# Local attention stage: reordered head and window projections, with their waits revised

A Trainium2 kernel in raw Bass, reviewed for correctness before it was run.

## The reference

~~~python
import numpy as np
import jax
import jax.numpy as jnp
def _softmax(x, axis=-1):
    return jax.nn.softmax(x, axis=axis)
def _gelu(x):
    return jax.nn.gelu(x, approximate=True)
def _silu(x):
    return jax.nn.silu(x)
def _sigmoid(x):
    return jax.nn.sigmoid(x)
def _layernorm(x, axis=-1, eps=1e-05):
    m = jnp.mean(x, axis=axis, keepdims=True)
    v = jnp.var(x, axis=axis, keepdims=True)
    return (x - m) / jnp.sqrt(v + eps)
def _scatter_add(tgt, idx, src, axis=0):
    return tgt.at[idx].add(src)
def _segment_sum(src, seg, n):
    return jax.ops.segment_sum(src, seg, n)
kernel_name = 'mk_macaron_d2_jaxref_r8_dd94d2'
def setup_inputs(seed: int=0):
    np.random.seed(seed)
    _w = jnp.asarray
    def _L0_attn_setup():
        import jax, jax.numpy as jnp
        import numpy as np
        B, L, D = (2, 256, 128)
        H, HD = (16, 64)
        LD = 32
        key = jax.random.key(seed)
        ks = jax.random.split(key, 6)
        s = lambda fan_in: 1.0 / np.sqrt(fan_in)
        x_bld = jax.random.normal(ks[0], (B, L, D), dtype=jnp.float32)
        Wq = jax.random.normal(ks[1], (D, H, HD), dtype=jnp.float32) * s(D)
        Wkv_down = jax.random.normal(ks[2], (D, LD), dtype=jnp.float32) * s(D)
        Wk_up = jax.random.normal(ks[3], (LD, H, HD), dtype=jnp.float32) * s(LD)
        Wv_up = jax.random.normal(ks[4], (LD, H, HD), dtype=jnp.float32) * s(LD)
        Wout = jax.random.normal(ks[5], (H, HD, D), dtype=jnp.float32) * s(H * HD)
        return {'x_bld': x_bld, 'Wq': Wq, 'Wkv_down': Wkv_down, 'Wk_up': Wk_up, 'Wv_up': Wv_up, 'Wout': Wout}
    _L0_attn_in = _L0_attn_setup()
    def _L0_ffn_setup():
        import jax, jax.numpy as jnp
        import numpy as np
        THRESHOLD = 0.1
        key = jax.random.key(seed)
        k1, k2, k3 = jax.random.split(key, 3)
        B, S, D, E = (4, 512, 128, 8)
        inputs = jax.random.normal(k1, (B, S, D), dtype=jnp.float32)
        gate_w = jax.random.normal(k2, (D, E), dtype=jnp.float32) * 0.02
        gate_b = jnp.zeros((E,), dtype=jnp.float32)
        expert_w = jax.random.normal(k3, (E, D, D), dtype=jnp.float32) * 0.02
        expert_b = jnp.zeros((E, D), dtype=jnp.float32)
        return {'inputs': inputs, 'gate_w': gate_w, 'gate_b': gate_b, 'expert_w': expert_w, 'expert_b': expert_b}
    _L0_ffn_in = _L0_ffn_setup()
    def _L1_attn_setup():
        import jax, jax.numpy as jnp
        import numpy as np
        HEADS = 16
        DIM_HEAD = 64
        HEIGHT = 16
        KERNEL = 5
        DILATION = 1
        ALPHA = 32 ** 2
        def stable_softmax(t, axis=-1, alpha=ALPHA):
            t = t / alpha
            t = t - jax.lax.stop_gradient(jnp.max(t, axis=axis, keepdims=True))
            return jax.nn.softmax(t * alpha, axis=axis)
        key = jax.random.key(seed)
        ks = jax.random.split(key, 5)
        b, n, dim = (4, 4097, 128)
        inner = HEADS * DIM_HEAD
        x = jax.random.normal(ks[0], (b, n, dim), dtype=jnp.float32)
        w_qkv = jax.random.normal(ks[1], (dim, 3 * inner), dtype=jnp.float32) * dim ** (-0.5)
        w_out = jax.random.normal(ks[2], (inner, dim), dtype=jnp.float32) * inner ** (-0.5)
        b_out = jax.random.normal(ks[3], (dim,), dtype=jnp.float32) * 0.02
        w_th = jax.random.normal(ks[4], (HEADS, HEADS), dtype=jnp.float32) * HEADS ** (-0.5)
        return {'x': x, 'w_qkv': w_qkv, 'w_out': w_out, 'b_out': b_out, 'w_th': w_th}
    _L1_attn_in = _L1_attn_setup()
    def _L1_ffn_setup():
        import jax, jax.numpy as jnp
        import numpy as np
        IN_DIM, OUT_DIM, N_PROTO, RANK = (128, 128, 32, 16)
        key = jax.random.key(seed)
        ks = jax.random.split(key, 5)
        x = jax.random.normal(ks[0], (2, 512, IN_DIM), dtype=jnp.float32)
        prototypes = jax.random.normal(ks[1], (N_PROTO, IN_DIM), dtype=jnp.float32) * 0.02
        B = jax.random.normal(ks[2], (N_PROTO, RANK, IN_DIM), dtype=jnp.float32) * 0.02
        A = jax.random.normal(ks[3], (N_PROTO, OUT_DIM, RANK), dtype=jnp.float32) * 0.02
        bias = jnp.zeros((N_PROTO, OUT_DIM), dtype=jnp.float32)
        temp = jnp.asarray(1.0, dtype=jnp.float32)
        return {'x': x, 'prototypes': prototypes, 'B': B, 'A': A, 'bias': bias, 'temp': temp}
    _L1_ffn_in = _L1_ffn_setup()
    _d = {'L0_attn_x_bld': _L0_attn_in['x_bld'], 'L0_attn_Wq': _L0_attn_in['Wq'], 'L0_attn_Wkv_down': _L0_attn_in['Wkv_down'], 'L0_attn_Wk_up': _L0_attn_in['Wk_up'], 'L0_attn_Wv_up': _L0_attn_in['Wv_up'], 'L0_attn_Wout': _L0_attn_in['Wout'], 'L0_ffn_gate_w': _L0_ffn_in['gate_w'], 'L0_ffn_gate_b': _L0_ffn_in['gate_b'], 'L0_ffn_expert_w': _L0_ffn_in['expert_w'], 'L0_ffn_expert_b': _L0_ffn_in['expert_b'], 'L1_attn_w_qkv': _L1_attn_in['w_qkv'], 'L1_attn_w_out': _L1_attn_in['w_out'], 'L1_attn_b_out': _L1_attn_in['b_out'], 'L1_attn_w_th': _L1_attn_in['w_th'], 'L1_ffn_prototypes': _L1_ffn_in['prototypes'], 'L1_ffn_B': _L1_ffn_in['B'], 'L1_ffn_A': _L1_ffn_in['A'], 'L1_ffn_bias': _L1_ffn_in['bias'], 'L1_ffn_temp': _L1_ffn_in['temp']}
    _x0 = _d['L0_attn_x_bld']
    _d['L0_attn_x_bld'] = jax.random.normal(jax.random.fold_in(jax.random.key(seed), 1), (16, 512, 128), dtype=_x0.dtype)
    del _x0
    return _d
def reference(L0_attn_x_bld, L0_attn_Wq, L0_attn_Wkv_down, L0_attn_Wk_up, L0_attn_Wv_up, L0_attn_Wout, L0_ffn_gate_w, L0_ffn_gate_b, L0_ffn_expert_w, L0_ffn_expert_b, L1_attn_w_qkv, L1_attn_w_out, L1_attn_b_out, L1_attn_w_th, L1_ffn_prototypes, L1_ffn_B, L1_ffn_A, L1_ffn_bias, L1_ffn_temp):
    def _L0_attn_ref(x_bld, Wq, Wkv_down, Wk_up, Wv_up, Wout):
        import jax, jax.numpy as jnp
        import numpy as np
        B, L, D = (2, 256, 128)
        H, HD = (16, 64)
        LD = 32
        q_blhd = jnp.einsum('bld,dhk->blhk', x_bld, Wq)
        latent_bll = jnp.einsum('bld,dc->blc', x_bld, Wkv_down)
        k_blhd = jnp.einsum('blc,chk->blhk', latent_bll, Wk_up)
        v_blhd = jnp.einsum('blc,chk->blhk', latent_bll, Wv_up)
        attn = jnp.einsum('bqhd,bkhd->bhqk', q_blhd, k_blhd) / jnp.sqrt(jnp.asarray(HD, dtype=x_bld.dtype))
        l = x_bld.shape[1]
        mask = (jnp.arange(l)[None, :] <= jnp.arange(l)[:, None])[None, None]
        neg_inf = jnp.finfo(attn.dtype).min
        attn = jax.nn.softmax(jnp.where(mask, attn, neg_inf), axis=-1)
        y_blhd = jnp.einsum('bhqk,bkhd->bqhd', attn, v_blhd)
        return jnp.einsum('bqhd,hdo->bqo', y_blhd, Wout)
    def _L0_ffn_ref(inputs, gate_w, gate_b, expert_w, expert_b):
        import jax, jax.numpy as jnp
        import numpy as np
        THRESHOLD = 0.1
        d = inputs.shape[-1]
        x = inputs.reshape(-1, d)
        gate_logits = jax.nn.softmax(x @ gate_w + gate_b, axis=-1)
        selected = (gate_logits >= THRESHOLD).astype(x.dtype)
        weights = gate_logits * selected
        wsum = jnp.sum(weights, axis=-1, keepdims=True)
        weights = weights / jnp.where(wsum == 0, jnp.ones_like(wsum), wsum)
        E = expert_w.shape[0]
        out = jnp.zeros((x.shape[0], expert_w.shape[-1]), dtype=x.dtype)
        for e in range(E):
            out = out + weights[:, e:e + 1] * (x @ expert_w[e] + expert_b[e])
        return out.reshape(*inputs.shape[:-1], out.shape[-1])
    def _L1_attn_ref(x, w_qkv, w_out, b_out, w_th):
        import jax, jax.numpy as jnp
        import numpy as np
        HEADS = 16
        DIM_HEAD = 64
        HEIGHT = 16
        KERNEL = 5
        DILATION = 1
        ALPHA = 32 ** 2
        def stable_softmax(t, axis=-1, alpha=ALPHA):
            t = t / alpha
            t = t - jax.lax.stop_gradient(jnp.max(t, axis=axis, keepdims=True))
            return jax.nn.softmax(t * alpha, axis=axis)
        b, n, dim = x.shape
        h, d = (HEADS, DIM_HEAD)
        height, K, dil = (HEIGHT, KERNEL, DILATION)
        pad = dil * (K - 1) // 2
        scale = d ** (-0.5)
        kernel_numel = K * height
        seq_pad = -(n - 1) % height
        xp = jnp.pad(x, ((0, 0), (0, seq_pad), (0, 0))) if seq_pad > 0 else x
        qkv = xp @ w_qkv
        q, k, v = jnp.split(qkv, 3, axis=-1)
        if n == 1:
            return v @ w_out + b_out
        out_bos = v[:, :1]
        def to_heads(t):
            return t.reshape(b, -1, h, d).transpose(0, 2, 1, 3)
        q, k, v = map(to_heads, (q, k, v))
        q = q * scale
        k_bos, k = (k[:, :, 0], k[:, :, 1:])
        v_bos, v = (v[:, :, 0], v[:, :, 1:])
        q = q[:, :, 1:]
        X = q.shape[2] // height
        k = k.reshape(b, h, X, height, d)
        v = v.reshape(b, h, X, height, d)
        kp = jnp.pad(k, ((0, 0), (0, 0), (pad, pad), (0, 0), (0, 0)))
        vp = jnp.pad(v, ((0, 0), (0, 0), (pad, pad), (0, 0), (0, 0)))
        idx = jnp.arange(X)[:, None] + jnp.arange(K)[None, :] * dil
        kw = kp[:, :, idx].reshape(b, h, X, kernel_numel, d)
        vw = vp[:, :, idx].reshape(b, h, X, kernel_numel, d)
        kb = jnp.broadcast_to(k_bos[:, :, None, None, :], (b, h, X, 1, d))
        vb = jnp.broadcast_to(v_bos[:, :, None, None, :], (b, h, X, 1, d))
        kw = jnp.concatenate([kb, kw], axis=3)
        vw = jnp.concatenate([vb, vw], axis=3)
        qw = q.reshape(b, h, X, height, d)
        sim = jnp.einsum('bhnid,bhnjd->bhnij', qw, kw)
        seq_len = X * height
        q_range = jnp.arange(seq_len).reshape(X, height)
        k_range = jnp.pad(jnp.arange(seq_len).reshape(X, height), ((pad, pad), (0, 0)), constant_values=seq_len)
        kr = k_range[idx].reshape(X, kernel_numel)
        mask = q_range[:, :, None] < kr[:, None, :]
        mask = jnp.pad(mask, ((0, 0), (0, 0), (1, 0)), constant_values=False)
        mask_value = -jnp.finfo(sim.dtype).max
        sim = jnp.where(mask[None, None], mask_value, sim)
        attn = stable_softmax(sim, axis=-1)
        attn = jnp.einsum('gh,bhnij->bgnij', w_th, attn)
        out = jnp.einsum('bhnij,bhnjd->bhnid', attn, vw)
        out = out.transpose(0, 2, 3, 1, 4).reshape(b, X * height, h * d)
        out = jnp.concatenate([out_bos, out], axis=1)
        return (out @ w_out + b_out)[:, :n]
    def _L1_ffn_ref(x, prototypes, B, A, bias, temp):
        import jax, jax.numpy as jnp
        import numpy as np
        IN_DIM, OUT_DIM, N_PROTO, RANK = (128, 128, 32, 16)
        lead = x.shape[:-1]
        xf = x.reshape(-1, IN_DIM)
        x2 = jnp.sum(xf * xf, axis=1, keepdims=True)
        p2 = jnp.sum(prototypes * prototypes, axis=1)
        d2 = x2 + p2[None, :] - 2.0 * (xf @ prototypes.T)
        dists = jnp.sqrt(jnp.maximum(d2, 0.0))
        t = jnp.maximum(jnp.abs(temp), 0.1)
        w = jax.nn.softmax(-dists / t, axis=1)
        topw, topi = jax.lax.top_k(w, 2)
        topw = topw / jnp.sum(topw, axis=1, keepdims=True)
        out = jnp.zeros((xf.shape[0], OUT_DIM), dtype=xf.dtype)
        for tslot in range(2):
            idx = topi[:, tslot]
            wt = topw[:, tslot:tslot + 1]
            h = jnp.einsum('nri,ni->nr', B[idx], xf)
            y = jnp.einsum('nor,nr->no', A[idx], h) + bias[idx]
            out = out + wt * y
        return out.reshape(*lead, OUT_DIM)
    x = L0_attn_x_bld
    x = x + 0.5 * _L0_ffn_ref(_layernorm(x, axis=-1), L0_ffn_gate_w, L0_ffn_gate_b, L0_ffn_expert_w, L0_ffn_expert_b)
    x = x + _L0_attn_ref(_layernorm(x, axis=-1), L0_attn_Wq, L0_attn_Wkv_down, L0_attn_Wk_up, L0_attn_Wv_up, L0_attn_Wout)
    x = x + 0.5 * _L0_ffn_ref(_layernorm(x, axis=-1), L0_ffn_gate_w, L0_ffn_gate_b, L0_ffn_expert_w, L0_ffn_expert_b)
    x = x + 0.5 * _L1_ffn_ref(_layernorm(x, axis=-1), L1_ffn_prototypes, L1_ffn_B, L1_ffn_A, L1_ffn_bias, L1_ffn_temp)
    x = x + _L1_attn_ref(_layernorm(x, axis=-1), L1_attn_w_qkv, L1_attn_w_out, L1_attn_b_out, L1_attn_w_th)
    x = x + 0.5 * _L1_ffn_ref(_layernorm(x, axis=-1), L1_ffn_prototypes, L1_ffn_B, L1_ffn_A, L1_ffn_bias, L1_ffn_temp)
    return x
_drawn_inputs = setup_inputs
def setup_inputs(seed=0):
    import zlib
    import numpy as np
    out = dict(_drawn_inputs(seed))
    spreads = {'L0_ffn_gate_b': (0.0, 0.1), 'L0_ffn_expert_b': (0.0, 0.1), 'L1_ffn_bias': (0.0, 0.1)}
    factors = {'L1_attn_b_out': 2.836, 'L1_ffn_B': 4.76, 'L1_ffn_A': 4.748}
    for name, (base, spread) in spreads.items():
        noise = np.random.default_rng([zlib.crc32(name.encode()), seed]).standard_normal(out[name].shape)
        drawn = base * np.exp(spread * noise) if base else spread * noise
        out[name] = jnp.asarray(drawn.astype(out[name].dtype))
    for name, factor in factors.items():
        out[name] = (out[name] * factor).astype(out[name].dtype)
    return out
~~~

## The kernel before

This version passed the check below.

Parts that the change does not touch are left out, as marked.

~~~python
import concourse.bass as bass
from concourse import mybir
from contextlib import ExitStack
F32 = mybir.dt.float32
BF16 = mybir.dt.bfloat16
F32R = mybir.dt.float32r
ALU = mybir.AluOpType
ACT = mybir.ActivationFunctionType
AX = mybir.AxisListType
P = 128
NB, L, D = 16, 512, 128
NT = L // P
H, HD = 16, 64
HG = 4
NE = 8
LD = 32
NPROTO, RANK = 32, 16
NR = NPROTO * RANK
QW = 32
NW = L // QW
KW = 65
EPS = 1e-5
GATE_MIN = 0.1
MASKED = -1e30
BIG = 1e30
# ... lines 26 to 28 left out
class Count:
    def __init__(self, m, name, per=1, free=0):
        self.sem, self.per, self.base = m.semaphore(name), per, free
# ... lines 32 to 46 left out
class Norm:
    def __init__(self, nc, m, tag, xnT, psT):
        self.nc, self.m, self.xnT, self.psT = nc, m, xnT, psT
        self.bn = Count(m, tag + "_bn_partials")
# ... lines 51 to 98 left out
    def act(self, eng, b, parity):
        eng.wait_ge(self.tr.sem, self.tr.at(b))
        self.nc.scalar.copy(self.xnT(parity), self.psT[:, 0:L]).then_inc(self.out.sem, 1)
def both_parities(eng, body):
    with eng.Fori(0, NB // 2) as i:
        for parity in range(2):
            body(i * 2 + parity, parity)
def moe_stage(nc, m, tag):
# ... lines 107 to 116 left out
    with ctx:
        sb = lambda n, s: ctx.enter_context(nc.sbuf_tensor(f"{tag}_{n}", s, F32))
# ... lines 119 to 131 left out
        w_zero = m.semaphore(f"{tag}_w_zeroed")
# ... lines 133 to 241 left out
        def _(act):
# ... lines 243 to 248 left out
            def body(b, par):
# ... lines 250 to 260 left out
                act.wait_ge(wt_ps.sem, wt_ps.at(b))
                nc.scalar.copy(wT[:, :], psW[:, 256:384]).then_inc(wt_sb.sem, 1)
                norm.act(act, b + 1, 1 - par)
                tile(1)
# ... lines 265 to 269 left out
        def _(pe):
# ... lines 271 to 280 left out
            def body(b, par):
# ... lines 282 to 290 left out
                nc.tensor.transpose(psW[:, 256:384], w[:, par, :, :].rearrange("p k e -> p (k e)"),
                                    m.ident[:, :]).then_inc(wt_ps.sem, 1)
                norm.pe(pe, b + 1)
                tile(1)
# ... lines 295 to 302 left out
def proto_stage(nc, m, tag):
# ... lines 304 to 312 left out
    with ctx:
        sb = lambda n, s: ctx.enter_context(nc.sbuf_tensor(f"{tag}_{n}", s, F32))
# ... lines 315 to 331 left out
        psH, psHT = m.ps[3:5], m.ps[5:7]
        norm = Norm(nc, m, tag, lambda par: xnT[:, par, :], psT)
        block = ctx.enter_context(nc.Block())
        @block.gpsimd
# ... lines 336 to 439 left out
        def _(act):
# ... lines 441 to 453 left out
            def body(b, par):
                def copy_back(k):
                    act.wait_ge(ht.sem, ht.at(b, k + 1))
                    nc.scalar.copy(hwT[:, :, k * P:(k + 1) * P],
                                   psHT[k % 2][:, :].rearrange("p (c t) -> p c t", t=P)).then_inc(ht_sb.sem, 1)
                squares(b + 1)
                norm.act(act, b + 1, 1 - par)
                act.wait_ge(wt_ps.sem, wt_ps.at(b))
                nc.scalar.copy(wT[:, :], psW[:, 256:384]).then_inc(wt_sb.sem, 1)
                copy_back(0)
                copy_back(1)
# ... lines 465 to 467 left out
                act.wait_ge(up.sem, up.at(b))
                nc.scalar.copy(upT[:, :], psU[:, :]).then_inc(up_sb.sem, 1)
            both_parities(act, body)
        @block.tensor
        def _(pe):
            def crosses(b, par):
                pe.wait_ge(norm.out.sem, norm.out.at(b))
                pe.wait_ge(wt_sb.sem, wt_sb.before(b))
                for k in range(NT):
                    last = nc.tensor.matmul(psD[:, k * NPROTO:(k + 1) * NPROTO], xnT[:, par, k * P:(k + 1) * P],
                                            m.protoT[:, :], start=True, stop=True)
                last.then_inc(cross.sem, 1)
            norm.pe(pe, 0, True)
            crosses(0, 0)
            def body(b, par):
                def down(k):
                    if k >= 2:
                        pe.wait_ge(hw_done.sem, hw_done.at(b, k - 1))
                    else:
                        pe.wait_ge(hw_done.sem, hw_done.before(b))
                    nc.tensor.matmul(psH[k % 2][:, :], xnT[:, par, k * P:(k + 1) * P],
                                     m.BT[:, :, :].rearrange("p c r -> p (c r)"), start=True, stop=True).then_inc(h.sem, 1)
                def turn(k):
# ... lines 491 to 496 left out
                    for q in range(NR // P):
                        last = nc.tensor.transpose(psHT[k % 2][:, q * P:(q + 1) * P], flat[:, q * P:(q + 1) * P],
                                                   m.ident[:, :])
                    last.then_inc(ht.sem, 1)
                down(0)
                norm.pe(pe, b + 1)
                down(1)
                pe.wait_ge(w_done.sem, w_done.at(b))
                nc.tensor.transpose(psW[:, 256:384], w[:, :, :].rearrange("p k n -> p (k n)"), m.ident[:, :]).then_inc(wt_ps.sem, 1)
                turn(0)
                crosses(b + 1, 1 - par)
# ... lines 508 to 522 left out
                for k in range(NT):
                    last = nc.tensor.transpose(psU[:, k * P:(k + 1) * P], upT[:, k * P:(k + 1) * P], m.ident[:, :])
                last.then_inc(o.sem, 1)
            both_parities(pe, body)
def latent_stage(nc, m, tag):
    NQ, NG = NT, H // HG
    NU = NQ * NG
    NPJ = H + 2
    LEAD = 3
    units = [(u // NG, u % NG) for u in range(NU)]
    c = lambda name, per=1, free=0: Count(m, f"{tag}_{name}", per, free)
    proj, high, low = c("projections", NPJ), c("high_halves", NPJ - 1), c("projections_done", NPJ)
    scores, mx, exp, inv = c("scores", 2 * NU), c("row_maxima", 2 * NU), c("probabilities", 2 * NU, 1), c("row_sums_inverted", NU)
    normed, turned = c("probabilities_normed", NU), c("probabilities_transposed", sum(q + 1 for q, _ in units), 1)
    z, z_sb, o, added = c("z", NU), c("z_copied", NU, 1), c("attended", NQ), c("x_added", NQ, 1)
    def by_dve(qb, k):
        return k >= 2 or (qb in (1, 2) and k == 1)
    all_jobs = [(u, k) for u, (qb, _) in enumerate(units) for k in range(qb + 1)]
    back = {True: c("pT_copied_dve", sum(by_dve(units[u][0], k) for u, k in all_jobs), 1),
            False: c("pT_copied_act", sum(not by_dve(units[u][0], k) for u, k in all_jobs), 1)}
    def copies(dve, n):
        return sum(by_dve(units[u][0], k) == dve for u, k in all_jobs[:n])
    def jobs_before(u):
        return sum(qb + 1 for qb, _ in units[:u])
    projections_of = {s: [s - LEAD] if s < NU - 1 else [2 * s - NU - 2, 2 * s - NU - 1] for s in range(LEAD, NU + 2)}
    assert [n for s in sorted(projections_of) for n in projections_of[s]] == list(range(NPJ))
    def unit_of(b, par, s):
        return (b, par, s) if s < NU else (b + 1, 1 - par, s - NU)
    ctx = ExitStack()
    with ctx:
        sb = lambda n, s, dt=F32: ctx.enter_context(nc.sbuf_tensor(f"{tag}_{n}", s, dt))
        xnT = sb("xnT", [P, 2, L])
        qS = sb("q_stack", [P, 2, H, L], F32R)
        latS = sb("latent_stack", [P, 2, L], F32R)
# ... lines 557 to 563 left out
        psS = m.psS[:, :].rearrange("p (h t) -> p h t", t=L)
        psP, psZ, psO, psJ = m.ps[4:6], m.ps[6][:, 0:P], m.ps[6][:, P:2 * P], m.ps[7]
        norm = Norm(nc, m, tag, lambda par: xnT[:, par, :], psJ)
        block = ctx.enter_context(nc.Block())
        @block.gpsimd
# ... lines 569 to 586 left out
        def _(dve):
            def lower(b, par, n):
                if n == 1:
                    dve.wait_ge(proj.sem, proj.at(b, n + 1))
                    nc.vector.tensor_copy(lat[:, par, :, :], psJ[:, 0:NT * LD].rearrange("p (k c) -> p k c", c=LD)).then_inc(low.sem, 1)
                    return
                dve.wait_ge(high.sem, high.at(b, max(n, 1)))
                stack, rows = (qS[:, par, n - 2, :], [(2 * LD, 4 * LD)]) if n else (latS[:, par, :], [(LD, 2 * LD), (3 * LD, P)])
# ... lines 595 to 636 left out
            norm.dve_apply(dve, 1)
            for n in range(NPJ):
                lower(0, 0, n)
            for s in range(LEAD):
# ... lines 641 to 650 left out
        def _(act):
            def raise_(b, par, n):
                if n != 1:
                    act.wait_ge(proj.sem, proj.at(b, n + 1))
                    nc.scalar.copy(qS[:, par, n - 2, :] if n else latS[:, par, :], psJ[:, :]).then_inc(high.sem, 1)
            def exponents(b, u, pair, first):
                n = (units[u][0] + 1) * P
# ... lines 658 to 668 left out
            def copy_back(b, u):
                for k in range(units[u][0] + 1):
                    if not by_dve(units[u][0], k):
                        n = jobs_before(u) + k
                        act.wait_ge(turned.sem, turned.at(b, n + 1))
                        nc.scalar.copy(pT[:, u % 2, k, :], psP[n % 2][:, :]).then_inc(back[False].sem, 1)
            def copy_z(b, u):
                qb, g = units[u]
                act.wait_ge(z.sem, z.at(b, u + 1))
                nc.scalar.copy(zT[:, qb % 2, g, :], psZ).then_inc(z_sb.sem, 1)
            def step(b, par, s, first=False):
                b_, _, u = unit_of(b, par, s)
# ... lines 681 to 697 left out
            norm.act(act, 0, 0)
            for n in range(NPJ):
                raise_(0, 0, n)
            norm.act(act, 1, 1)
# ... lines 702 to 709 left out
        def _(pe):
            def project(b, par, n):
# ... lines 712 to 715 left out
                if n == 1:
                    for k in range(NT):
                        last = nc.tensor.matmul(psJ[:, k * LD:(k + 1) * LD], xnT[:, par, k * P:(k + 1) * P],
                                                m.Wdown[:, 0:LD], start=True, stop=True)
                    last.then_inc(proj.sem, 1)
                else:
                    w = m.Wqk0[:, n - 2, :] if n else m.Wdown[:, :]
                    nc.tensor.matmul(psJ[:, :], w, xnT[:, par, :], start=True, stop=True).then_inc(proj.sem, 1)
            def score(b, par, u, first):
                qb, g = units[u]
# ... lines 726 to 741 left out
            def turn(b, u, blocks):
                pe.wait_ge(normed.sem, normed.at(b, u + 1))
                for k in blocks:
# ... lines 745 to 751 left out
                    for j in range(HG):
                        last = nc.tensor.transpose(psP[n % 2][:, j * P:(j + 1) * P], p[:, u % 4, j, k * P:(k + 1) * P],
                                                   m.ident[:, :])
                    last.then_inc(turned.sem, 1)
            def attend(b, par, u):
# ... lines 757 to 768 left out
                for k in range(qb + 1):
                    for j in range(HG):
                        last = nc.tensor.matmul(psZ[j * LD:(j + 1) * LD, :], lat[:, par, k, :],
                                                pT[:, u % 2, k, j * P:(j + 1) * P], start=(k == 0), stop=(k == qb))
                last.then_inc(z.sem, 1)
            def project_out(b, qb):
                pe.wait_ge(z_sb.sem, z_sb.at(b, NG * (qb + 1)))
                for g in range(NG):
                    last = nc.tensor.matmul(psO, zT[:, qb % 2, g, :], m.Wvo0[:, g, :], start=(g == 0), stop=(g == NG - 1))
                last.then_inc(o.sem, 1)
            def step(b, par, s, first=False):
                b_, par_, u = unit_of(b, par, s)
                score(b_, par_, u, first)
                if s >= 3:
                    b_, par_, u = unit_of(b, par, s - 3)
                    attend(b_, par_, u)
                if s >= 2:
                    b_, _, u = unit_of(b, par, s - 2)
                    turn(b_, u, range(min(units[u][0] + 1, 2)))
                jobs = projections_of.get(s, [])
                for n in jobs[:1]:
                    project(b + 1, 1 - par, n)
                if s >= 2:
                    turn(b_, u, range(2, units[u][0] + 1))
                for n in jobs[1:]:
                    project(b + 1, 1 - par, n)
                if s >= 6 and (s - 6) % NG == 0:
                    project_out(b, (s - 6) // NG)
            pe.sem_inc(turned.sem, 1)
            norm.pe(pe, 0, True)
            for n in range(NPJ):
                project(0, 0, n)
            pe.wait_ge(low.sem, low.at(0))
            norm.pe(pe, 1)
            for s in range(LEAD):
                step(0, 0, s, True)
            def body(b, par):
                for s in range(LEAD, LEAD + NU):
                    step(b, par, s)
                pe.wait_ge(low.sem, low.at(b + 1))
                norm.pe(pe, b + 2)
            both_parities(pe, body)
def local_stage(nc, m, tag):
    NBK, WB = L // P, P // QW
    NG = H // HG
    NPJ = H + NBK
    head_of = {n: n - n // (HG + 1) for n in range(NPJ) if n % (HG + 1) != HG}
    c = lambda name, per=1, free=0: Count(m, f"{tag}_{name}", per, free)
    scores, mx, exp, inv = c("scores", H), c("row_maxima", H), c("probabilities", H), c("row_sums_inverted", H)
    normed, turned = c("probabilities_normed", H), c("probabilities_transposed", H)
    back_act, back_dve = c("pT_copied_act", H // 2), c("pT_copied_dve", H // 2)
    proj, proj_act, proj_dve = c("projections", NPJ), c("projections_copied_act", NPJ // 2), c("projections_copied_dve", NPJ // 2)
    keys = c("windows_copied")
    z, z_act, z_dve = c("z", NW), c("z_copied_act", NW // 2), c("z_copied_dve", NW // 2)
    first, o, o_sb, oT, added = c("first_token"), c("attended"), c("attended_copied"), c("attended_transposed"), c("x_added", 1, 1)
    cleared = m.semaphore(f"{tag}_margins_cleared")
    ctx = ExitStack()
    with ctx:
        sb = lambda n, s: ctx.enter_context(nc.sbuf_tensor(f"{tag}_{n}", s, F32))
        xnT = sb("xnT", [P, 2, QW + L])
        kwin = sb("kwin", [P, 2, NW, KW])
        xwin = sb("xwin", [KW, 2, NW, D])
        qT = sb("qT", [P, H, L])
        p = sb("p", [P, 2, H, KW])
        pT = sb("pT", [KW, 2, H, P])
        zT = sb("zT", [P, H, L])
        ot = sb("ot", [P, L])
        nmax = sb("nmax", [P, 2, H])
        rsum = sb("rsum", [P, 2, H])
        rinv = sb("rinv", [P, 2, H])
        psS, psP, psZ = m.ps[0:4], m.ps[4:6], m.ps[6:8]
        norm = Norm(nc, m, tag, lambda par: xnT[:, par, QW - 1:QW - 1 + L], psZ[1])
        block = ctx.enter_context(nc.Block())
        @block.gpsimd
        def _(pool):
            def normalise(b, bk):
                for g in range(NG):
                    pg = p[:, bk % 2, g * HG:(g + 1) * HG, :]
                    pool.wait_ge(inv.sem, inv.at(b, bk * NG + g + 1))
                    nc.gpsimd.tensor_tensor(pg, pg, bc(rinv[:, bk % 2, g * HG:(g + 1) * HG], 2, KW), ALU.mult).then_inc(normed.sem, 1)
            norm.pool_rstd(pool, 0)
            normalise(0, 0)
            def body(b, par):
                for bk in range(1, NBK):
                    normalise(b, bk)
                    if bk == 1:
                        norm.pool_rstd(pool, b + 1)
                normalise(b + 1, 0)
            both_parities(pool, body)
        def copy_projection(copy, b, par, n):
            if n in head_of:
                return copy(qT[:, head_of[n], :], psZ[n % 2][:, :])
            w = n // (HG + 1) * WB
            return copy(xwin[:, par, w:w + WB, :], psZ[n % 2][0:KW, :].rearrange("k (w d) -> k w d", d=D))
        @block.vector
        def _(dve):
            dve.sem_inc(added.sem, 1)
            nc.vector.memset(xnT[:, :, :], 0.0).then_inc(cleared, 1)
            def windows(b, par):
                dve.wait_ge(norm.out.sem, norm.out.at(b))
                nc.vector.tensor_copy(kwin[:, par, :, 0:QW], xnT[:, par, 0:L].rearrange("p (w k) -> p w k", k=QW))
                nc.vector.tensor_copy(kwin[:, par, :, QW:2 * QW], xnT[:, par, QW:QW + L].rearrange("p (w k) -> p w k", k=QW))
                nc.vector.tensor_copy(kwin[:, par, :, 2 * QW:KW], bc(xnT[:, par, QW - 1:QW], 1, NW)).then_inc(keys.sem, 1)
            def projection(b, par, n):
                dve.wait_ge(proj.sem, proj.at(b, n + 1))
                copy_projection(nc.vector.tensor_copy, b, par, n).then_inc(proj_dve.sem, 1)
            def maximum(b, u):
                bk, g = divmod(u, NG)
                dve.wait_ge(scores.sem, scores.at(b, u + 1))
                nc.vector.tensor_reduce(nmax[:, bk % 2, g * HG:(g + 1) * HG],
                                        psS[g][:, 0:HG * KW].rearrange("p (h k) -> p h k", k=KW),
                                        AX.X, ALU.max, negate=True).then_inc(mx.sem, 1)
            def invert(b, u):
                bk, g = divmod(u, NG)
                dve.wait_ge(exp.sem, exp.at(b, u + 1))
                hs = slice(g * HG, (g + 1) * HG)
                nc.vector.reciprocal(rinv[:, bk % 2, hs], rsum[:, bk % 2, hs]).then_inc(inv.sem, 1)
            def copy_z(b, n):
                dve.wait_ge(z.sem, z.at(b, n + 1))
                nc.vector.tensor_copy(zT[:, :, n * QW:(n + 1) * QW], psZ[1][:, :].rearrange("p (h q) -> p h q", q=QW)).then_inc(z_dve.sem, 1)
            def copy_back(b, u):
                bk, g = divmod(u, NG)
                dve.wait_ge(turned.sem, turned.at(b, u + 1))
                nc.vector.tensor_copy(pT[:, bk % 2, g * HG:(g + 1) * HG, :],
                                      psP[1][0:KW, :].rearrange("k (h q) -> k h q", q=P)).then_inc(back_dve.sem, 1)
            norm.dve_stats(dve, 0)
            norm.dve_apply(dve, 0, True)
            windows(0, 0)
            for n in range(1, NPJ, 2):
                projection(0, 0, n)
            for g in range(NG):
                maximum(0, g)
                if g:
                    invert(0, g - 1)
            invert(0, 3)
            copy_back(0, 1)
            copy_back(0, 3)
            def body(b, par):
                for bk in range(1, NBK):
                    u, w = bk * NG, (bk - 1) * WB
                    maximum(b, u)
                    if bk > 1:
# ... lines 911 to 927 left out
                copy_back(b, H - 1)
                for n in range(3, NPJ, 2):
                    projection(b + 1, 1 - par, n)
                maximum(b + 1, 0)
# ... lines 932 to 943 left out
                xb = m.x[:, bass.ds(b * NT, NT), :]
                nc.vector.tensor_tensor(xb, xb, psZ[1][:, :].rearrange("p (k o) -> p k o", o=D), ALU.add).then_inc(added.sem, 1)
            both_parities(dve, body)
        @block.scalar
        def _(act):
            def projection(b, par, n):
                act.wait_ge(proj.sem, proj.at(b, n + 1))
                copy_projection(nc.scalar.copy, b, par, n).then_inc(proj_act.sem, 1)
            def exponents(b, u):
                bk, g = divmod(u, NG)
# ... lines 954 to 959 left out
            def copy_z(b, n):
                act.wait_ge(z.sem, z.at(b, n + 1))
                nc.scalar.copy(zT[:, :, n * QW:(n + 1) * QW], psZ[0][:, :].rearrange("p (h q) -> p h q", q=QW)).then_inc(z_act.sem, 1)
            def copy_back(b, u):
                bk, g = divmod(u, NG)
                act.wait_ge(turned.sem, turned.at(b, u + 1))
                nc.scalar.copy(pT[:, bk % 2, g * HG:(g + 1) * HG, :],
                               psP[0][0:KW, :].rearrange("k (h q) -> k h q", q=P)).then_inc(back_act.sem, 1)
            act.wait_ge(cleared, 1)
            norm.act(act, 0, 0)
            for n in range(0, NPJ, 2):
                projection(0, 0, n)
            for g in range(NG):
                exponents(0, g)
            copy_back(0, 0)
            copy_back(0, 2)
            def body(b, par):
                for bk in range(1, NBK):
                    u, w = bk * NG, (bk - 1) * WB
                    exponents(b, u)
                    if bk == NBK - 1:
                        norm.act(act, b + 1, 1 - par)
                    exponents(b, u + 1)
                    copy_z(b, w)
                    exponents(b, u + 2)
                    exponents(b, u + 3)
                    copy_back(b, u)
                    copy_z(b, w + 2)
                    copy_back(b, u + 2)
                for n in range(0, NPJ, 2):
                    projection(b + 1, 1 - par, n)
                exponents(b + 1, 0)
                copy_z(b, NW - 4)
                exponents(b + 1, 1)
                exponents(b + 1, 2)
                copy_z(b, NW - 2)
                exponents(b + 1, 3)
                copy_back(b + 1, 0)
                act.wait_ge(first.sem, first.at(b))
                nc.scalar.activation(ot[:, 0:1], psZ[0][:, 0:1], ACT.Identity, bias=m.b_out[:, 0:1])
                act.wait_ge(o.sem, o.at(b))
                nc.scalar.activation(ot[:, 1:L], psZ[1][:, 0:L - 1], ACT.Identity, bias=m.b_out[:, 0:1]).then_inc(o_sb.sem, 1)
                copy_back(b + 1, 2)
            both_parities(act, body)
        @block.tensor
        def _(pe):
            def project(b, par, n):
                if n >= 2:
                    copied = (proj_act, proj_dve)[n % 2]
                    pe.wait_ge(copied.sem, copied.at(b, n // 2))
                if n in head_of:
                    last = nc.tensor.matmul(psZ[n % 2][:, :], m.Wqk1[:, head_of[n], :], xnT[:, par, QW:QW + L], start=True, stop=True)
                else:
                    pe.wait_ge(keys.sem, keys.at(b))
                    for j in range(WB):
                        last = nc.tensor.transpose(psZ[n % 2][0:KW, j * D:(j + 1) * D],
                                                   kwin[:, par, n // (HG + 1) * WB + j, :], m.ident[:, :])
                last.then_inc(proj.sem, 1)
            def score(b, par, u, first_block=False):
                bk, g = divmod(u, NG)
                if not first_block:
                    pe.wait_ge(exp.sem, exp.at(b, u - NG + 1))
                if u == NG - 1:
                    pe.wait_ge(proj_act.sem, proj_act.at(b))
                    pe.wait_ge(proj_dve.sem, proj_dve.at(b))
                out = psS[g]
                nc.tensor.matmul(out[:, 0:HG * KW], m.identb[:, :],
                                 m.window[:, min(bk, 1), :, :].rearrange("p h k -> p (h k)"),
                                 start=True, stop=False, skip_group_check=True)
                for i in range(HG):
                    for j in range(WB):
                        q = bk * P + j * QW
                        last = nc.tensor.matmul(out[j * QW:(j + 1) * QW, i * KW:(i + 1) * KW],
                                                qT[:, g * HG + i, q:q + QW], kwin[:, par, bk * WB + j, :],
                                                start=False, stop=(i == HG - 1), skip_group_check=True)
                last.then_inc(scores.sem, 1)
            def turn(b, u):
                bk, g = divmod(u, NG)
                if u >= 2:
                    back = (back_act, back_dve)[u % 2]
                    pe.wait_ge(back.sem, back.at(b, u // 2))
                pe.wait_ge(normed.sem, normed.at(b, u + 1))
                for i in range(HG):
                    last = nc.tensor.transpose(psP[u % 2][0:KW, i * P:(i + 1) * P], p[:, bk % 2, g * HG + i, :],
                                               m.ident[:, :])
                last.then_inc(turned.sem, 1)
            def attend(b, par, n):
                bk, j = divmod(n, WB)
                if j == 0:
                    pe.wait_ge(back_act.sem, back_act.at(b, (bk + 1) * NG // 2))
                    pe.wait_ge(back_dve.sem, back_dve.at(b, (bk + 1) * NG // 2))
                if n == 1:
                    pe.wait_ge(added.sem, added.before(b))
                elif n == 9:
                    pe.wait_ge(norm.out.sem, norm.out.at(b + 1))
                elif n in (12, 13):
                    copied = (proj_act, proj_dve)[n % 2]
                    pe.wait_ge(copied.sem, copied.at(b + 1))
                elif n >= 2:
                    copied = (z_act, z_dve)[n % 2]
                    pe.wait_ge(copied.sem, copied.at(b, n // 2))
                nc.tensor.matmul(psZ[n % 2][:, :], xwin[:, par, n, :], pT[:, bk % 2, :, j * QW:(j + 1) * QW],
                                 start=True, stop=True).then_inc(z.sem, 1)
            norm.pe(pe, 0, True)
            pe.wait_ge(norm.out.sem, norm.out.at(0))
            for n in range(NPJ):
                project(0, 0, n)
            pe.wait_ge(proj_act.sem, proj_act.at(0))
            pe.wait_ge(proj_dve.sem, proj_dve.at(0))
            for g in range(NG):
                score(0, 0, g, True)
            for g in range(NG):
                turn(0, g)
            def body(b, par):
                for bk in range(1, NBK):
                    u, w = bk * NG, (bk - 1) * WB
                    score(b, par, u)
                    if bk > 1:
                        turn(b, u - 1)
                    if bk == NBK - 1:
                        pe.wait_ge(z_dve.sem, z_dve.at(b, 4))
                        norm.pe(pe, b + 1)
# ... lines 1082 to 1096 left out
                turn(b, H - 1)
                for n in range(2, NPJ):
                    project(b + 1, 1 - par, n)
                for g in range(NG):
                    score(b + 1, 1 - par, g)
                    attend(b, par, NW - WB + g)
                pe.wait_ge(back_act.sem, back_act.at(b))
                pe.wait_ge(back_dve.sem, back_dve.at(b))
                turn(b + 1, 0)
                turn(b + 1, 1)
                pe.wait_ge(z_act.sem, z_act.at(b))
                nc.tensor.matmul(psZ[0][:, 0:2], m.M_first[:, :], xnT[:, par, QW - 1:QW + 1], start=True, stop=True).then_inc(first.sem, 1)
                pe.wait_ge(z_dve.sem, z_dve.at(b))
                for h in range(H):
                    last = nc.tensor.matmul(psZ[1][:, :], m.M1[:, h, :], zT[:, h, :], start=(h == 0), stop=(h == H - 1))
                last.then_inc(o.sem, 1)
                turn(b + 1, 2)
                turn(b + 1, 3)
                pe.wait_ge(o_sb.sem, o_sb.at(b))
                for k in range(NT):
                    last = nc.tensor.transpose(psZ[1][:, k * D:(k + 1) * D], ot[:, k * P:(k + 1) * P], m.ident[:, :])
                last.then_inc(oT.sem, 1)
            both_parities(pe, body)
def program(nc, x_in, Wq0, Wkv_down, Wk_up, Wv_up, Wout0, gate_w, gate_b, expert_w, expert_b,
            w_qkv, w_out, b_out, w_th, prototypes, Bf, Af, bias1, temp, out):
    ctx = ExitStack()
    with ctx:
        class m:
            in_stage = []
            @classmethod
            def semaphore(cls, name):
                cls.in_stage.append(nc.alloc_semaphore(name))
                return cls.in_stage[-1]
            @classmethod
            def end_stage(cls):
# ... lines 1132 to 1134 left out
        sb = lambda n, s, dt=F32: ctx.enter_context(nc.sbuf_tensor(n, s, dt))
        m.x = sb("x_res", [P, (NB + 2) * NT, D])
        m.ident = sb("ident", [P, P])
        m.neg_half = sb("neg_half", [P, NT])
        m.xn = sb("xn", [P, NT, D])
# ... lines 1140 to 1160 left out
        m.Wdown = sb("Wdown", [P, HG * LD])
        m.Wqk1 = sb("Wqk1", [P, H, D])
        m.M1 = sb("M1", [P, H, D])
        m.M_first = sb("M_first", [P, D])
# ... lines 1165 to 1168 left out
        m.psS = ctx.enter_context(nc.psum_tensor("banks0to3", [P, 4 * 512], F32))
        m.ps = [m.psS[:, i * 512:(i + 1) * 512] for i in range(4)]
        m.ps += [ctx.enter_context(nc.psum_tensor(f"bank{i}", [P, 512], F32))[:, :] for i in range(4, 8)]
# ... lines 1172 to 1178 left out
        stored = nc.alloc_semaphore("stored")
# ... lines 1180 to 1185 left out
def prep_stage(nc, m, a):
    def sem(name):
        return m.semaphore("prep_" + name)
# ... lines 1189 to 1194 left out
    NC = H // 2
    ctx = ExitStack()
    with ctx:
        sb = lambda n, s, dt=F32: ctx.enter_context(nc.sbuf_tensor("prep_" + n, s, dt))
# ... lines 1199 to 1267 left out
        def _(pool):
            for tile, value in ((m.ident[:, :], 0.0), (m.neg_half[:, :], -0.5), (m.eps[:, :], EPS),
                                (m.half[:, :, :], 0.5), (ones[:, :], 1.0), (m.x[:, NB * NT:, :], 0.0)):
                nc.gpsimd.memset(tile, value).then_inc(filled, 1)
# ... lines 1272 to 1275 left out
            pool.wait_ge(filled, 6)
            nc.gpsimd.affine_select(out=m.ident[:, :], in_=m.ident[:, :], compare_op=ALU.not_equal, fill=1.0,
                                    base=0, pattern=[[-1, P]], channel_multiplier=1).then_inc(ident_ready, 1)
            pool.wait_ge(ident_ready, 1)
            pool.wait_ge(masks0, 2)
            nc.gpsimd.affine_select(out=causal[:, :], in_=causal[:, :], compare_op=ALU.is_ge, fill=MASKED,
                                    base=0, pattern=[[-1, P]], channel_multiplier=1).then_inc(masks1, 1)
            for j in range(P // QW):
                q = slice(j * QW, (j + 1) * QW)
                pool.wait_ge(masks1, 1 + 2 * j)
                own = window[q, :, :, QW:2 * QW].rearrange("p a h k -> p (a h) k")
                nc.gpsimd.affine_select(out=own, in_=own, compare_op=ALU.is_ge, fill=MASKED,
                                        base=0, pattern=[[0, 2 * HG], [-1, QW]], channel_multiplier=1).then_inc(masks1, 1)
                pool.wait_ge(masks1, 2 + 2 * j)
                top = window[q, :, :, 0:16].rearrange("p a h k -> p (a h) k")
                nc.gpsimd.affine_select(out=top, in_=top, compare_op=ALU.is_ge, fill=MASKED,
                                        base=15, pattern=[[0, 2 * HG], [0, 16]], channel_multiplier=-1).then_inc(masks1, 1)
            pool.wait_ge(masks1, 1 + 2 * (P // QW))
            nc.gpsimd.memset(window[0:QW, 0, :, 0:QW], MASKED).then_inc(masks2, 1)
            nc.gpsimd.iota(back[:, :], pattern=[[-1, NPROTO]], base=NPROTO, channel_multiplier=0).then_inc(masks2, 1)
            pool.wait_ge(masks2, 2)
            pool.wait_ge(ident_ready, 1)
            nc.gpsimd.tensor_copy(m.causal[:, :], causal[:, :]).then_inc(masks_ready, 1)
            nc.gpsimd.tensor_copy(m.window[:, :, :, :], window[:, :, :, :]).then_inc(masks_ready, 1)
            nc.gpsimd.tensor_copy(m.identb[:, :], m.ident[:, :]).then_inc(masks_ready, 1)
            nc.gpsimd.tensor_copy(m.rank_back[:, :], back[:, :]).then_inc(masks_ready, 1)
        @block.vector
# ... lines 1303 to 1319 left out
        def _(act):
            for n, (dst, srcs) in enumerate(groups):
# ... lines 1322 to 1324 left out
                if len(dst.shape) == 3:
                    src = src.rearrange("p (c n) -> p c n", c=len(srcs))
                nc.scalar.copy(dst, src).then_inc(copied, 1)
            Wqk1 = m.Wqk1[:, :, :].rearrange("p (q c s) n -> p q c s n", s=2, c=4)
            Wqk0 = m.Wqk0[:, :, :].rearrange("p (c s) (r n) -> p c s r n", s=2, n=LD)
            act.wait_ge(products, 8)
            for s in range(2):
                for q in range(2):
                    nc.scalar.mul(Wqk1[:, q, :, s, :], m.ps[2 * s + q][:, :].rearrange("p (c n) -> p c n", c=4), HD ** -0.5)
                for r in range(HG):
                    nc.scalar.mul(Wqk0[:, :, s, r, :], m.ps[4 + s][:, 0:NC * LD].rearrange("p (c n) -> p c n", c=NC), HD ** -0.5)
            for j in range(HG):
                q = slice(j * LD, (j + 1) * LD)
                last = nc.scalar.copy(m.Wvo0[q, :, :], m.ps[6 + j % 2][q, :].rearrange("p (g o) -> p g o", o=D))
            last.then_inc(products_copied, 1)
            act.wait_ge(folded, 1)
            for j in range(4):
                nc.scalar.copy(m.M1[:, j * 4:(j + 1) * 4, :], m.ps[j][:, :].rearrange("p (h o) -> p h o", o=D))
            nc.scalar.copy(m.M_first[:, :], m.ps[4][:, 0:D])
            nc.scalar.copy(m.proto_sq[:, :], m.ps[5][:, 0:NPROTO])
        @block.tensor
        def _(pe):
            pe.wait_ge(loaded, 16 * m.n_loads)
            pe.wait_ge(ident_ready, 1)
            for n, (dst, srcs) in enumerate(groups):
# ... lines 1350 to 1352 left out
                for j, src in enumerate(srcs):
                    last = nc.tensor.transpose(m.ps[n % 8][:, j * rows:(j + 1) * rows], src, m.ident[0:rows, 0:rows])
                last.then_inc(turned, 1)
            pe.wait_ge(copied, len(groups))
# ... lines 1357 to 1387 left out
_INS = ['L0_attn_x_bld', 'L0_attn_Wq', 'L0_attn_Wkv_down', 'L0_attn_Wk_up', 'L0_attn_Wv_up', 'L0_attn_Wout',
        'L0_ffn_gate_w', 'L0_ffn_gate_b', 'L0_ffn_expert_w', 'L0_ffn_expert_b', 'L1_attn_w_qkv', 'L1_attn_w_out',
        'L1_attn_b_out', 'L1_attn_w_th', 'L1_ffn_prototypes', 'L1_ffn_B', 'L1_ffn_A', 'L1_ffn_bias', 'L1_ffn_temp']
def kernel(**inputs):
# ... lines 1392 to 1397 left out
    for name in _INS:
# ... lines 1399 to 1402 left out
        args.append(nc.dram_tensor(f"in_{name}", a.shape, _mybir.dt.from_np(a.dtype), kind="ExternalInput").ap())
    out = nc.dram_tensor("out", (NB, L, D), F32, kind="ExternalOutput").ap()
    program(nc, *args, out)
    r = _run(nc, [arrays], core_ids=[0])
    return r.results[0]["out"]
~~~

## The change

The twenty projection jobs per sequence in `local_stage` are renumbered so that the sixteen head projections come first and the four groups of window transposes come last. All of `qT` is then in SBUF before the last transposes are issued, and the rotation of the two `psZ` banks itself proves this to TensorE. The extra wait in `score` on both copy counters is dropped, the wait on the key windows is made once, at the first transpose job, and the `head_of` table goes away.

~~~diff
--- before.py
+++ after.py
@@ -810,10 +810,9 @@
             both_parities(pe, body)
 def local_stage(nc, m, tag):
     NBK, WB = L // P, P // QW
     NG = H // HG
-    NPJ = H + NBK
-    head_of = {n: n - n // (HG + 1) for n in range(NPJ) if n % (HG + 1) != HG}
+    NPJ = H + NG
     c = lambda name, per=1, free=0: Count(m, f"{tag}_{name}", per, free)
     scores, mx, exp, inv = c("scores", H), c("row_maxima", H), c("probabilities", H), c("row_sums_inverted", H)
     normed, turned = c("probabilities_normed", H), c("probabilities_transposed", H)
     back_act, back_dve = c("pT_copied_act", H // 2), c("pT_copied_dve", H // 2)
@@ -855,11 +854,11 @@
                         norm.pool_rstd(pool, b + 1)
                 normalise(b + 1, 0)
             both_parities(pool, body)
         def copy_projection(copy, b, par, n):
-            if n in head_of:
-                return copy(qT[:, head_of[n], :], psZ[n % 2][:, :])
-            w = n // (HG + 1) * WB
+            if n < H:
+                return copy(qT[:, n, :], psZ[n % 2][:, :])
+            w = (n - H) * WB
             return copy(xwin[:, par, w:w + WB, :], psZ[n % 2][0:KW, :].rearrange("k (w d) -> k w d", d=D))
         @block.vector
         def _(dve):
             dve.sem_inc(added.sem, 1)
@@ -1006,23 +1005,21 @@
             def project(b, par, n):
                 if n >= 2:
                     copied = (proj_act, proj_dve)[n % 2]
                     pe.wait_ge(copied.sem, copied.at(b, n // 2))
-                if n in head_of:
-                    last = nc.tensor.matmul(psZ[n % 2][:, :], m.Wqk1[:, head_of[n], :], xnT[:, par, QW:QW + L], start=True, stop=True)
+                if n < H:
+                    last = nc.tensor.matmul(psZ[n % 2][:, :], m.Wqk1[:, n, :], xnT[:, par, QW:QW + L], start=True, stop=True)
                 else:
-                    pe.wait_ge(keys.sem, keys.at(b))
+                    if n == H:
+                        pe.wait_ge(keys.sem, keys.at(b))
                     for j in range(WB):
                         last = nc.tensor.transpose(psZ[n % 2][0:KW, j * D:(j + 1) * D],
-                                                   kwin[:, par, n // (HG + 1) * WB + j, :], m.ident[:, :])
+                                                   kwin[:, par, (n - H) * WB + j, :], m.ident[:, :])
                 last.then_inc(proj.sem, 1)
             def score(b, par, u, first_block=False):
                 bk, g = divmod(u, NG)
                 if not first_block:
                     pe.wait_ge(exp.sem, exp.at(b, u - NG + 1))
-                if u == NG - 1:
-                    pe.wait_ge(proj_act.sem, proj_act.at(b))
-                    pe.wait_ge(proj_dve.sem, proj_dve.at(b))
                 out = psS[g]
                 nc.tensor.matmul(out[:, 0:HG * KW], m.identb[:, :],
                                  m.window[:, min(bk, 1), :, :].rearrange("p h k -> p (h k)"),
                                  start=True, stop=False, skip_group_check=True)
~~~

## The check

The check is the build for the chip, then a run in the instruction-level simulator with its race detector on. The run must end, and the outputs must be finite and agree with the reference within bounds. The ways it can end:

A. it passes
B. a data race: two accesses to the same memory (SBUF, PSUM or DRAM) that nothing orders, a PSUM bank conflict among them
C. a semaphore race: a wait that different increments can meet, or an increment or clear that is not ordered with a wait and can change what the wait sees
D. deadlock or hang: instructions wait on each other for ever, whether the build finds the cycle, the simulator stops, or the run times out
E. NaN or inf turns up in an output or on the way
F. wrong values: finite, but they differ from the reference by more than the check allows
G. a read of memory that was never written or still holds another tile's data, or an access out of bounds
H. the build refuses the kernel: no space, an operand or instruction that the hardware rules do not allow, or a check of the builder such as low-precision accumulation
I. the chip stops the program with an error

## The review, before the run

**Job numbering.** `NPJ = H + NG` is 16 + 4 = 20, as before, so `NPJ // 2` is still 10 for `proj_act` and `proj_dve`. Jobs 0 to 15 write `qT[:, n, :]`. Jobs 16 to 19 give `w = (n - H) * WB` = 0, 4, 8, 12, which covers all 16 windows. The producer reads `kwin[:, par, (n - H) * WB + j, :]`, the same index. ScalarE takes even n and VectorE odd n; every loop (`range(0, NPJ, 2)`, `range(1, NPJ, 2)`, `range(3, NPJ, 2)`) keeps its count. No code shown still uses `head_of`.

**`qT`, read after write, where the wait was removed.** This deserves the least trust. In the body, TensorE issues jobs 2 to 19 and then `score(b + 1, 1 - par, g)`. Job n waits on `copied.at(b, n // 2)`.
- Job 16 needs eight ScalarE copies, which are n = 0, 2, …, 14.
- Job 17 needs eight VectorE copies, which are n = 1, 3, …, 15.

All sixteen heads are therefore in SBUF before the first score. In the old order head 15 was job 18, which no later job's wait covered.

Even there the deleted wait was redundant. `score(…, 3)` follows `attend` 12 and 13, which wait for `copied.at(b + 1)` on both counters. In the prologue both counters are awaited in full before `score(0, 0, g, True)`.

**`qT`, write after read.** `qT` has one buffer. Jobs 2 and up follow every score of sequence b in TensorE's program, and matmuls complete in program order (the Trainium skill, "PSUM — Partial Sum Buffer"). A copy that waits on `proj` is thus behind those reads. Jobs 0 and 1 were heads 0 and 1 before, so their unseen placement is no riskier.

**`kwin`.** The wait on `keys` moves from job 4 to `n == H`. Jobs 17 to 19 and all scores of that sequence follow it on the same engine, so one wait suffices. Jobs 0 to 15 read `xnT` and never `kwin`. For `xnT`, `attend` 9 waits on `norm.out.at(b + 1)`, and the prologue waits on it directly.

**`xwin`.** It is double-buffered by parity. Jobs 18 and 19 may still be uncopied at the first scores, but scores do not read `xwin`, and `attend(b, par, 12)` reads the other parity. The first reader of the new half is `attend(b + 1, …, 0)`, after the full waits at attends 12 and 13. Writers follow the reads of two sequences earlier through TensorE's order and `proj`.

**`psZ` banks.** Job n reuses bank n % 2 after the copy of job n − 2. Bank 0 now ends with a transpose (job 18) instead of a head. Attend 12 takes that bank after ten ScalarE copies, and attend 13 takes bank 1 after ten VectorE copies. Transposes fill partitions 0 to 64 and all 512 columns, and the copy reads exactly `[0:KW, :]`. The next users of both banks are full-width matmuls with `start=True`, so no stale accumulation state matters.

**Deadlock.** The later `keys` wait is weaker. The old code needed `windows` to run before VectorE's copy of job 5. The contiguous loop from 3 therefore places it before that loop, ahead of the new wait too. `score` for u = 0 still needs `exp.at(b + 1, -3)`, which ScalarE increments before its projection loop.

**Semaphore counts.** Increments and their engines are unchanged: 20 on `proj`, 10 on each copy counter, one on `keys`. No wait exceeds what is produced, and the extra sequence at b + 1 = NB is handled as before.

**Numerics.** The same matmuls and transposes run on the same data in float32, and nothing accumulates across jobs. Some heads move between ScalarE and VectorE copies, which is only a copy.

**Remaining doubt.** Parts of the VectorE and TensorE bodies and the methods of `Count` are not shown. They are unchanged, and the new order asks nothing new of them.

Chances: A 94%, B 3%, C 0.5%, D 1%, E 0.2%, F 0.7%, G 0.3%, H 0.2%, I 0.1%.

Forecast: A

## The result

The version passed the check.

## Which parts matter

Each of these was run through the same check:

- the change without its part at lines 814 to 815 (from `NPJ = H + NBK`) of the kernel before: passed the check
- the change without its part at lines 1022 to 1024 (from `if u == NG - 1:`) of the kernel before: passed the check

## Why

**The removed wait on `qT`.** `score` reads `qT[:, g * HG + i, q:q + QW]`, and ScalarE and VectorE write it from `psZ`. With the wait in `score` gone, the bank rotation in `project` orders the two: `pe.wait_ge(copied.sem, copied.at(b, n // 2))`.

- Job 16 waits for eight ScalarE copies, which are heads 0, 2, …, 14.
- Job 17 waits for eight VectorE copies, which are heads 1, 3, …, 15.
- Both jobs stand before every score of that sequence in TensorE's code, so all sixteen heads are written first.

A second chain covers the same reads for the last group. In the body the order is `score` 0, `attend` 12, `score` 1, `attend` 13, `score` 2, `attend` 14, `score` 3. The branch `elif n in (12, 13)` waits for all ten copies of each engine, so `score` 3 follows both waits. The prologue waits for both counters in full before its first score.

In the old numbering head 15 was job 18, because 18 − 18 // 5 = 15. No later ScalarE job existed to wait for its copy, so in the body it would have been `attend` 12 that covered it. That combination, the old order with the wait deleted, was not run.

The version that keeps the three lines in `score` also passed, so those waits can be met in the new order. The pass of the full change shows that the check does not need them there.

**The new indices.** Producer and consumer must agree. `copy_projection` uses `w = (n - H) * WB` and `project` uses `(n - H) * WB + j`, so jobs 16 to 19 fill windows 0 to 15 once each.

A plausible slip is to leave `n // (HG + 1) * WB` in the copy. It gives 12 for n = 16, 17, 18 and 19. Windows 0 to 11 of `xwin` would then never be written, and the first `attend` would read them (not run).

**The count of jobs.** `NPJ = H + NG` and `NPJ = H + NBK` both give 20, since L // P = 4 and H // HG = 4. The version that keeps the old two lines passed, as it must: the count is equal and `head_of` is merely an unused table.

The equality holds at these sizes but not at all sizes. The number of window groups is NW // WB, which is L // P, so `NBK` is the name that follows the shape. With L = 1024 the new form would make four groups where eight are needed (not run).

**`kwin`.** `if n == H: pe.wait_ge(keys.sem, keys.at(b))` guards the first read of `kwin` for a sequence. Jobs 17 to 19 and that sequence's scores come later on the same engine. Without it the order would rest on an indirect chain: job 15 waits for VectorE's copies up to job 13, and those from job 3 on stand after `windows` in VectorE's program, as the old wait at job 4 required (not run).

**Banks and counts.** Each job from 2 on still waits for the copy of job n − 2 in its bank. `proj` still gets 20 increments and each copy counter ten. `attend` 12 and 13 take the banks over only after all ten copies.

**What is not settled.** No run separates the two chains that protect `qT`. The placement of jobs 0 and 1 and of `windows` in the loop bodies, and the methods of `Count`, lie in lines left out above; the change leaves them as they were in a version that passed.

## On a chip

No run on a chip is shown. The code now lets the last group's scores rely, as those of the other groups did before, on waits that stand before earlier work in TensorE's stream; the Trainium skill, "TensorE: Matmul & The Clock Gate", says matmuls keep program order but weight loads can be pulled ahead of matmuls in flight. Nothing shown says how such a load stands to an earlier wait, so that part of the order rests on the simulator's pass.

## The review in hindsight

The forecast was right. The deciding step was the count for jobs 16 and 17: eight copies on each engine are exactly the sixteen heads, so every score follows the writes it reads.

The review also noticed that `attend` 12 and 13 wait for both counters in full before `score` 3. That makes the deleted wait doubly covered, and even redundant in the old order. This last claim follows from the code but was not run. The check of both index formulas and of the moved `keys` wait closed the other open places.

There is one omission, without effect on the letter. "`NPJ = H + NG` is 16 + 4 = 20, as before" is right at these sizes. The review did not say that the number of window groups is `NBK`, that is L // P, and that `NG` counts head groups. `w = (n - H) * WB` beside `NW = L // QW` shows it: the jobs must cover NW // WB groups. At the given sizes both are four, and the run without that part passed too.

## What to carry to other kernels

When a change deletes a wait, list the reads and overwrites it guarded and find, for each, something that still orders it, such as an earlier wait on the same engine whose count covers the last conflicting access; here jobs 16 and 17 cover all sixteen heads. When jobs are renumbered, evaluate the producer's and the consumer's index formula for the first and last job of each kind. A run that passes with a deleted wait put back shows only that the wait can be met, not that it was needed.
